# A change to a kernel

A Trainium2 kernel in raw Bass for eight cores. Each change is traced through the code before it is run; then its result is given, and at the end why.

## The inputs

From the reference program:

~~~python
kernel_name = 'mk_conv_seq_d4_conv_nchw512_r4_8c0bff'
~~~

The reference program's inputs, by name, type and shape, before any split over the cores:

~~~text
x: float32 [16, 128, 16, 16]
L0_conv_lpu_w: float32 [128, 1, 3, 3]
L0_conv_qkv_w: float32 [384, 128]
L0_conv_out_w: float32 [128, 128]
L0_conv_cpb_w1: float32 [128, 2]
L0_conv_cpb_w2: float32 [16, 128]
L0_conv_logits_scale: float32 [16, 1, 1]
L0_conv_gamma1: float32 [128]
L0_conv_beta1: float32 [128]
L0_conv_gamma2: float32 [128]
L0_conv_beta2: float32 [128]
L0_conv_pw1_w: float32 [512, 128]
L0_conv_dw_w: float32 [512, 1, 3, 3]
L0_conv_pw2_w: float32 [128, 512]
L0_conv_sr_scale: float32 []
L0_conv_sr_bias: float32 []
L0_conv_rs1: float32 [128]
L0_conv_rs2: float32 [128]
L1_conv_w1s: float32 [32, 128, 1, 1]
L1_conv_w1a: float32 [32, 32, 1, 1]
L1_conv_w2s: float32 [32, 32, 3, 3]
L1_conv_w2a: float32 [32, 32, 3, 3]
L1_conv_w3s: float32 [128, 32, 1, 1]
L1_conv_w3a: float32 [128, 128, 1, 1]
L1_conv_g1: float32 [32]
L1_conv_b1: float32 [32]
L1_conv_m1: float32 [32]
L1_conv_v1: float32 [32]
L1_conv_g2: float32 [32]
L1_conv_b2: float32 [32]
L1_conv_m2: float32 [32]
L1_conv_v2: float32 [32]
L1_conv_g3: float32 [128]
L1_conv_b3: float32 [128]
L1_conv_m3: float32 [128]
L1_conv_v3: float32 [128]
L2_conv_q1_w: float32 [64, 128]
L2_conv_q1_b: float32 [64]
L2_conv_bn1_g: float32 [64]
L2_conv_bn1_b: float32 [64]
L2_conv_bn1_m: float32 [64]
L2_conv_bn1_v: float32 [64]
L2_conv_q2_w: float32 [32, 64]
L2_conv_q2_b: float32 [32]
L2_conv_bn2_g: float32 [32]
L2_conv_bn2_b: float32 [32]
L2_conv_bn2_m: float32 [32]
L2_conv_bn2_v: float32 [32]
L2_conv_p1_w: float32 [64, 64]
L2_conv_p1_b: float32 [64]
L2_conv_fus_w: float32 [128, 128, 3, 3]
L2_conv_fus_b: float32 [128]
L2_conv_bn3_g: float32 [128]
L2_conv_bn3_b: float32 [128]
L2_conv_bn3_m: float32 [128]
L2_conv_bn3_v: float32 [128]
L2_conv_gamma: float32 [1]
L3_conv_Wq: float32 [128, 128]
L3_conv_bq: float32 [128]
L3_conv_Wk: float32 [128, 128]
L3_conv_bk: float32 [128]
L3_conv_Wv: float32 [128, 128]
L3_conv_bv: float32 [128]
L3_conv_Wo: float32 [128, 128]
L3_conv_bo: float32 [128]
~~~

## The kernel

This version passes the check below. Parts that the changes do not touch are left out, as marked.

~~~python
import math
from contextlib import ExitStack
import numpy as np
import concourse.bass as bass
from concourse import mybir
F32 = mybir.dt.float32
BF16 = mybir.dt.bfloat16
I32 = mybir.dt.int32
ALU = mybir.AluOpType
ACT = mybir.ActivationFunctionType
AX = mybir.AxisListType
CORES = 8
IMAGES, C, H, W = 16, 128, 16, 16
B = IMAGES // CORES
PX = H * W
NPX = B * PX
# ... lines 17 to 35 left out
P1 = 32
GR = 4
OS = P1 // GR
C2, C4 = C // 2, C // 4
TXW = C2 + C + C4
EW = C + C4
KX = 3
LN_EPS, BN_EPS, NORM_MIN = 8e-8, 1e-5, 1e-12
ROOT2 = float(np.float32(math.sqrt(2.0)))
PAR = ["lpu"] * TAPS + ["g1", "b1", "g2", "b2", "rs1", "rs2", "srs", "srb", "ls"] \
    + ["v"] * 6 + ["g"] * 6 + ["m"] * 6 + ["b"] * 6 + ["cb"] * 6 + ["p1b", "gamma", "bq", "bk", "bo", "bv"]
COL = {name: PAR.index(name) for name in PAR}
BNS = 6
RAWW = P1 + KX * P1 + C
ACT_OS = (1, 4, 6)
ACT_OUT = {o for i, o in enumerate(P1 * j + k for k in range(P1) for j in range(GR)) if i * 13 % 32 < 13}
PACKS = {
    "early": [("par", len(PAR)), ("ident", C), ("cw2", NH)],
    "attn": [("wqkv", 3 * C), ("same_head", C), ("headmask", HG), ("raw", RAWW)],
    "ffn": [("wo", C), ("pw1", HID), ("dwc", HC * TAPS), ("pw2", HC * C)],
    "adder": [("w1a", OS), ("w2a", TAPS * OS), ("w3a", C), ("sel8", OS * P1), ("sel32", 2 * P1 - 1), ("half8", P1), ("half32", C), ("fold", C)],
    "late": [("q1", C2), ("fus", TAPS * C), ("l3", 4 * C)],
}
WIDTH = {pack: sum(n for _, n in parts) for pack, parts in PACKS.items()}
INPUTS = {"x": (B, C, PX), "cpb": (2, C + CPB), "mask": (C - WT, 2 * PAIR + NH * WT), "dw": (len(DENSE[0]) * TAPS * C,), "narrow": (C2, KX * C4 + C2), **{p: (C, n) for p, n in WIDTH.items()}}
class Chain:
    def __init__(self, eng, sem):
        self.eng, self.sem, self.n = eng, sem, 0
    def mark(self, ins):
        self.n += 1
        ins.then_inc(self.sem, 1)
        return self.n
    def wait(self, n=None):
        self.eng.wait_ge(self.sem, self.n if n is None else n)
# ... lines 70 to 72 left out
def build(nc, dram, out):
    ctx = ExitStack()
    with ctx:
        def sb(name, shape, dt=F32):
            return ctx.enter_context(nc.sbuf_tensor(name, shape, dt))
        def sem(name):
            return ctx.enter_context(nc.semaphore(name))
# ... lines 80 to 86 left out
        par, ident, cw2 = part["par"], part["ident"], part["cw2"]
# ... lines 88 to 99 left out
        narrow = sb("narrow", [C2, KX * C4 + C2])
        q2, p1 = narrow[:, 0:KX * C4], narrow[:, KX * C4:KX * C4 + C2]
# ... lines 102 to 104 left out
        zeros = sb("zeros", [C, NPX], BF16)
# ... lines 106 to 110 left out
        shift1, shift2 = sb("shift1", [C, C]), sb("shift2", [KX * P1, KX, C])
# ... lines 112 to 116 left out
        bn_sd, bn_t, bn_scale, bn_bias, bn_nscale = (small[:, 6 * i:6 * i + 6] for i in range(5))
        lscale, eps_bn, eps_ln, one, y_bias, centre3, q_bias, o_bias, junk, mean_w = (small[:, 30 + i:31 + i] for i in range(10))
# ... lines 119 to 138 left out
        t1, t3 = sb("t1", [C, NPX]), sb("t3", [C, NPX])
        parts = sb("parts", [C, B, PX])
        a1x = sb("a1x", [KX * P1, B, PH, W])
        t2p = sb("t2p", [C, B, PH, PW])
        a2 = sb("a2", [P1, B, PX])
        DVE_SLOTS, ACT_SLOTS = 8, 6
        dve_slot = prob[:].rearrange("k b r p h i -> k (b r p h i)")[:, 0:DVE_SLOTS * NPX].rearrange("p (s n) -> p s n", s=DVE_SLOTS)
# ... lines 146 to 156 stand in the diff
        x5 = sb("x5", [C, B, PX])
        q_s, k_s, vw = qn, kn, xw
        low3, sum4, rec4 = sb("low3", [C, B, 2]), sb("sum4", [C, B, 2]), sb("rec4", [C, B, 2])
        pix, pix_t = (t[:].rearrange("p b (h n) -> p b h n", h=2) for t in (qk_sq, rnorm))
        result = sb("result", [C, B, PX])
        PB = ctx.enter_context(nc.psum_tensor("PB", [C, 8, NPX], F32))
        early_in, cpb_in, attn_in, ffn_in, dw_in, adder_in, late_in, narrow_in, tab_out, pos_in, mask_in, stored = (
            sem(n) for n in ("early_in", "cpb_in", "attn_in", "ffn_in", "dw_in", "adder_in", "late_in", "narrow_in", "tab_out", "pos_in", "mask_in", "stored"))
        x_in = [sem(f"x_in{b}") for b in range(B)]
        dve_own, act_own, pool_own = sem("dve_own"), sem("act_own"), sem("pool_own")
        zeroed, ls_dve, diag_dve, diag_act, gate_pe, gate_dve, tab_pe, tab_act, ident_pool, sd_act, halves_dve, pw2_act, pw2_pool, pw2_dve, ffw_pool, b2_pe, b2_act, \
            wvo_pe, wvo_act, maskl_pool, zeros_pool = (sem(n) for n in (
                "zeroed", "ls_dve", "diag_dve", "diag_act", "gate_pe", "gate_dve", "tab_pe", "tab_act", "ident_pool", "sd_act", "halves_dve", "pw2_act", "pw2_pool", "pw2_dve",
                "ffw_pool", "b2_pe", "b2_act", "wvo_pe", "wvo_act", "maskl_pool", "zeros_pool"))
        ls_act, t3_act, xw_pool, raw2_dve, wide_pool, x4p_pool, py2_pool = (sem(n) for n in ("ls_act", "t3_act", "xw_pool", "raw2_dve", "wide_pool", "x4p_pool", "py2_pool"))
        pad_act, lpu_pe, x1_act, x1_dve, qk_pe, v_pe, sq_act, nrm_pe, nrm_act, kn_dve, qbd_dve, qn_dve, qbd_act, vbd_act, score_pe, top_dve, sub_pe, exp_act, \
            prob_dve, pv_pe, ot_act, ot_dve, mean_dve, proj_pe = (sem(n) for n in (
                "pad_act", "lpu_pe", "x1_act", "x1_dve", "qk_pe", "v_pe", "sq_act", "nrm_pe", "nrm_act", "kn_dve", "qbd_dve", "qn_dve", "qbd_act", "vbd_act", "score_pe",
                "top_dve", "sub_pe", "exp_act", "prob_dve", "pv_pe", "ot_act", "ot_dve", "mean_dve", "proj_pe"))
        lsq_act, var_pe, sd1_act, res_act, x2_dve, hid_pe, hid_act, dense_pe, prod_act, sum_pool, h2_act, h2_dve, h23_act, y_pe = (sem(n) for n in (
            "lsq_act", "var_pe", "sd1_act", "res_act", "x2_dve", "hid_pe", "hid_act", "dense_pe", "prod_act", "sum_pool", "h2_act", "h2_dve", "h23_act", "y_pe"))
        rec1_dve, rep1_pe, lnt1_act, rec2_dve, rep2_pe, lnt2_act = (sem(n) for n in ("rec1_dve", "rep1_pe", "lnt1_act", "rec2_dve", "rep2_pe", "lnt2_act"))
        ysq_act, yvar_pe, ysd_act, yres_act, x3_dve = (sem(n) for n in ("ysq_act", "yvar_pe", "ysd_act", "yres_act", "x3_dve"))
        c1_pe, t1_act, t1_dve, acc1_pe, parts_dve, fold1_pe, a1_act, edge_dve, c2_pe, t2_act, t2_dve, acc2_pe, fold2_pe, a2_act, c3_pe, t3_dve, acc3_pe, sum3_dve, x4_act = (
# ... lines 181 to 190 stand in the diff
            return par[0:n, COL[name] + k:COL[name] + k + 1]
        def bn(ap, k, lo=0, hi=C):
            return ap[lo:hi, k:k + 1]
        def inside(t, b):
            return t[:, b, 1:1 + H, 1:1 + W]
        def shifted(t, b, tap):
            return t[:, b, tap // KX:tap // KX + H, tap % KX:tap % KX + W]
        def rows(ap):
            return ap.rearrange("p (y x) -> p y x", y=H)
        def window_pair(b, p):
            base = x1[:, b, :]
            return bass.AP(base.tensor, base.offset + p * WS * W + SHIFT, [list(base.ap[0]), [WS, 2], [W, WS], [1, WS]])
        def bank(b, k):
# ... lines 204 to 209 stand in the diff
            + [(3, 0, P1 * j + k) for k in range(P1) for j in range(GR)]
        VECTOR, SCALAR = range(2)
        def engine(layer, u):
            return SCALAR if (u in ACT_OUT if layer == 3 else u in ACT_OS) else VECTOR
        count = [0, 0]
        numbered = []
# ... lines 216 to 223 left out
        def _(sp):
            for b in range(B):
                sp.dma_start(x_raw[:, b], dram["x"][b]).then_inc(x_in[b], 16)
            sp.dma_start(tiles["attn"][:, :], dram["attn"]).then_inc(attn_in, 16)
# ... lines 228 to 237 left out
            sp.dma_start(narrow[:, :], dram["narrow"]).then_inc(narrow_in, 16)
# ... lines 239 to 243 left out
        def _(pool):
# ... lines 245 to 251 left out
            pool.tensor_copy(ident_b[:, :], ident).then_inc(ident_pool, 1)
            pool.tensor_scalar(bias_keys[0:WT].rearrange("k p (w i) -> k (p w) i", w=2), ident[0:WT, 0:WT].unsqueeze(1).to_broadcast([WT, 4, WT]), 16.0, None, ALU.mult).then_inc(ident_pool, 1)
# ... lines 254 to 257 left out
                else:
                    pool.wait_ge(x1_dve, 1)
                for p in range(2):
                    pool.tensor_copy(xw[:, b, p].rearrange("p (w y x) -> p w y x", w=2, y=WS), window_pair(b, p)).then_inc(xw_pool, 1)
            pool.wait_ge(attn_in, 16)
            pool.wait_ge(ls_act, 1)
            pool.tensor_scalar(maskl, headmask, lscale, None, ALU.mult).then_inc(maskl_pool, 1)
            for t in (x2p, hid, a1x, t2p, x4p, py2):
                pool.memset(t[:], 0.0).then_inc(zeroed, 1)
            pool.wait_ge(ffn_in, 16)
            pool.wait_ge(dw_in, 16)
            own.link(pool.tensor_scalar(ffw[:, :, CENTRE], ffw[:, :, CENTRE], 1.0, None, ALU.add))
            for m in DENSE[0]:
                pool.tensor_tensor(ffw[:, m], ffw[:, m], pw1[:, C * m:C * m + C].unsqueeze(1).to_broadcast([C, TAPS, C]), ALU.mult).then_inc(ffw_pool, 1)
            pool.wait_ge(pw2_act, HC + 1)
            for m in range(HC):
                own.mark(pool.tensor_scalar(pw2m[:, m], pw2[:, m], pw2_mean[:, m:m + 1], None, ALU.subtract))
            own.wait()
            pool.tensor_scalar(pw2c[:], pw2m[:], col("srs"), None, ALU.mult).then_inc(pw2_pool, 1)
            pool.tensor_scalar(wo_mean[:, :], wo, 1.0 / C, None, ALU.mult).then_inc(pw2_pool, 1)
            pool.wait_ge(raw2_dve, 1)
            pool.tensor_copy(shift1[:, :].rearrange("p (g o) -> p g o", g=GR), raw2[:, 0:P1].unsqueeze(1).to_broadcast([C, GR, P1])).then_inc(wide_pool, 1)
            for g in range(GR):
                pool.tensor_copy(shift2[:, :, P1 * g:P1 * g + P1], raw2[0:KX * P1, P1:P1 + KX * P1].rearrange("p (t o) -> p t o", t=KX)).then_inc(wide_pool, 1)
            pool.tensor_scalar(q_bias, col("bq"), float(C) ** -0.5, None, ALU.mult).then_inc(ffw_pool, 1)
            for b in range(B):
                for k in range(1, TAPS):
                    pool.wait_ge(prod_act, TAPS * b + k + 1)
                    acc = conv[:, SPARSE[b + 1] - 1]
                    own.link(pool.tensor_tensor(acc, products[:, b, k], acc if k > 1 else products[:, b, 0], ALU.add))
                pool.sem_inc(sum_pool, 1)
            for b in range(B):
                pool.wait_ge(x4_act, b + 1)
                pool.tensor_copy(inside(x4p, b), rows(x4[:, b])).then_inc(x4p_pool, 1)
            pool.wait_ge(x4p_pool, B)
            for b in range(B):
                pool.wait_ge(py2_act, b + 1)
                for k in range(KX):
                    if b + k:
                        pool.wait_ge(py2_pool, KX * b + k)
                    lo, at = C4 * k, 2 + PW + 1 - k
                    dst = py2[lo:lo + C4, b, at:at + H * PW].rearrange("p (y x) -> p y x", x=PW)[:, :, 0:W]
                    pool.tensor_copy(dst, rows(py2_row[lo:lo + C4, b])).then_inc(py2_pool, 1)
        @block.scalar
        def _(act):
# ... lines 303 to 306 left out
            act.activation(lscale, lscale, ACT.Exp).then_inc(ls_act, 1)
            for t in DIAG_ACT:
                act.activation(diag[:, t], ident, ACT.Copy, scale=col("lpu", t)).then_inc(diag_act, 1)
            act.wait_ge(x_in[0], 16)
            act.wait_ge(zeroed, 1)
            act.copy(inside(xp, 0), rows(x_raw[:, 0])).then_inc(pad_act, 1)
# ... lines 313 to 317 left out
            act.activation(bn_sd, par[:, COL["v"]:COL["v"] + BNS], ACT.Sqrt, bias=eps_bn).then_inc(sd_act, 1)
            act.wait_ge(lpu_pe, 1)
            act.copy(x1[:, 0, 0:PX], PB[:, 0, 0:PX]).then_inc(x1_act, 1)
            act.copy(x1[:, 0, PX:PX + SHIFT], PB[:, 0, 0:SHIFT]).then_inc(x1_act, 1)
# ... lines 322 to 327 left out
            act.activation(junk, junk, ACT.Exp)
            act.wait_ge(zeroed, 7)
            act.wait_ge(maskl_pool, 1)
            def half_masks(b):
                act.wait_ge(qn_dve, b + 1)
                for h in range(2):
                    act.activation(qbd[:, b, h], qn[:, b], ACT.Copy, scale=maskl[:, h:h + 1]).then_inc(qbd_act, 1)
            def values(b):
                act.wait_ge(v_pe, b + 1)
                for p in range(2):
                    base = vbd[:, 2 * b + p]
                    dst = bass.AP(base.tensor, base.offset, [list(base.ap[0]), [HG * P1, RG], [P1 + HD, HG], [1, HD]])
                    act.copy(dst, PB[:, 6 + b, C * p:C * p + C].rearrange("k (r h d) -> k r h d", r=RG, h=HG)).then_inc(vbd_act, 1)
            def exps(b):
                for r in range(RG):
                    act.wait_ge(sub_pe, RG * b + r + 1)
                    act.activation(prob[:, b, r].rearrange("k p h i -> k (p h i)"), bank(b, r), ACT.Exp).then_inc(exp_act, 1)
            def residual(b):
                act.activation(res[:, b], x1[:, b, 0:PX], ACT.Identity, bias=col("b1"), scale=col("rs1")).then_inc(res_act, 1)
# ... lines 347 to 357 left out
            for m in range(HC):
                act.activation(pw2m[:, m], pw2[:, m], ACT.Copy, scale=1.0 / C, accum_out=pw2_mean[:, m:m + 1]).then_inc(pw2_act, 1)
            act.activation(centre3, dwc[:, 3, CENTRE:CENTRE + 1], ACT.Identity, bias=one).then_inc(pw2_act, 1)
# ... lines 361 to 363 left out
            reorder(act.copy, 0, 0).then_inc(ot_act, 1)
            act.activation(junk, junk, ACT.Sqrt)
            def norm1(b):
# ... lines 367 to 369 left out
                act.activation(ln_r[:, b], bank(b, 0)[:, 0:2], ACT.Sqrt, bias=eps_ln).then_inc(sd1_act, 1)
                act.activation(normed[:, b], bank(b, 3)[:, 0:PX], ACT.Copy, scale=col("g1")).then_inc(lnt1_act, 1)
            def hidden(b):
                for i, m in enumerate((*DEPTH[b], HC - 1)):
                    act.wait_ge(hid_pe, SPARSE[b] + i + 1)
                    act.copy(inside(hid, SPARSE[b] + i), rows(bank(b, m)[:, 0:PX])).then_inc(hid_act, 1)
                act.wait_ge(hid_act, SPARSE[b + 1])
                act.wait_ge(pw2_act, HC + 1)
            def chunk3(b, some):
                for k in some:
                    t = taps[k]
                    act.activation(products[:, b, k], shifted(hid, SPARSE[b + 1] - 1, t), ACT.Copy, scale=dwc[:, 3, t:t + 1] if k else centre3).then_inc(prod_act, 1)
            def residual2(b):
                act.wait_ge(x2_dve, b + 1)
                act.activation(rows(res[:, b]), inside(x2p, b), ACT.Identity, bias=col("b2"), scale=col("rs2")).then_inc(yres_act, 1)
            def squared_relu(src, m, b, done):
                own.link(act.activation(h2[:, m, b], src, ACT.Relu))
                act.activation(h2[:, m, b], h2[:, m, b], ACT.Square).then_inc(done, 1)
            def norm2(b):
                act.wait_ge(y_pe, b + 1)
                act.activation(ln_sq[:, b], bank(b, 2)[:, 0:PX], ACT.Square, bias=y_bias).then_inc(ysq_act, 1)
                act.wait_ge(yvar_pe, b + 1)
                act.activation(ln_r[:, b], bank(b, 1)[:, 0:2], ACT.Sqrt, bias=eps_ln).then_inc(ysd_act, 1)
                act.activation(normed[:, b], bank(b, 2)[:, 0:PX], ACT.Identity, bias=y_bias).then_inc(lnt2_act, 1)
            norm1(0)
            act.wait_ge(pv_pe, 4)
            reorder(act.copy, 1, 0).then_inc(ot_act, 1)
# ... lines 397 to 410 left out
            act.copy(y_bias, PB[:, 3, NPX - 1:NPX]).then_inc(b2_act, 1)
# ... lines 412 to 415 left out
            act.copy(wvo[:, :], PB[:, 7, 0:C]).then_inc(wvo_act, 1)
            act.activation(o_bias, PB[:, 7, C:C + 1], ACT.Identity, bias=col("bo")).then_inc(wvo_act, 1)
            act.wait_ge(sum_pool, 2)
            squared_relu(conv[:, SPARSE[2] - 1].rearrange("p y x -> p (y x)"), 3, 1, h23_act)
            def distance(src, bias, i):
# ... lines 421 to 425 left out
                act.activation(slot[:, 0:PX] if len(src.shape) == 2 else slot, src, ACT.Abs, bias=bias, scale=0.5).then_inc(unit_act, 1)
# ... lines 427 to 429 left out
            def first_relu(b):
                act.wait_ge(fold1_pe, b + 1)
                act.activation(a1x[:, b, 1:1 + H], rows(PB[0:KX * P1, 4 * b + 1, 0:PX]), ACT.Relu, bias=bn(bn_bias, 0, 0, KX * P1),
                               scale=bn(bn_nscale, 0, 0, KX * P1)).then_inc(a1_act, 1)
            act.wait_ge(c1_pe, 1)
            act.copy(t1[:, 0:PX], bank(0, 0)[:, 0:PX]).then_inc(t1_act, 1)
# ... lines 436 to 441 left out
            act.copy(inside(t2p, 0), rows(bank(0, 2)[:, 0:PX])).then_inc(t2_act, 1)
# ... lines 443 to 447 left out
            for tap, os, i in layer_units(2, SCALAR):
                distance(t2p[:, :, tap // KX:tap // KX + H, tap % KX:tap % KX + W], n2a[:, tap * OS + os:tap * OS + os + 1], i)
            act.activation(junk, junk, ACT.Exp)
            for b in range(B):
                act.wait_ge(fold2_pe, b + 1)
                act.activation(a2[:, b], PB[0:P1, 5 + b, 0:PX], ACT.Relu, bias=bn(bn_bias, 1, 0, P1), scale=bn(bn_nscale, 1, 0, P1)).then_inc(a2_act, 1)
            act.wait_ge(c3_pe, 1)
            act.copy(t3[:, 0:PX], PB[:, 0, 0:PX]).then_inc(t3_act, 1)
            act.wait_ge(t3_dve, 1)
            for _, o, i in layer_units(3, SCALAR):
                distance(PB[:, 0:B, 0:PX], n3a[:, o:o + 1], i)
            for b in range(B):
                act.wait_ge(sum3_dve, b + 1)
# ... lines 461 to 479 stand in the diff
            for b in range(B):
                act.wait_ge(fus_pe, b + 1)
                act.activation(x5[:, b], PB[:, 4 * b + 2, 0:PX], ACT.Relu, bias=bn(bn_bias, 5), scale=bn(bn_scale, 5)).then_inc(x5_act, 1)
            for b in range(B):
                act.wait_ge(qk3_pe, b + 1)
                act.activation(q_s[:, b], PB[:, 4 * b, 0:PX], ACT.Identity, bias=q_bias, scale=float(C) ** -0.5).then_inc(q3_act, 1)
            for b in range(B):
                act.wait_ge(low3_dve, b + 1)
                for h in range(2):
                    act.activation(pix[:, b, h], PB[:, 4 * b + 1, PX * h:PX * h + PX], ACT.Exp, bias=low3[:, b, h:h + 1], accum_out=sum4[:, b, h:h + 1]).then_inc(exp3_act, 1)
            for b in range(B):
                act.wait_ge(turn3_pe, b + 1)
                act.copy(pix_t[:, b, 0], PB[:, 4 * b + 3, 0:PX]).then_inc(pt_act, 1)
        @block.vector
        def _(dve):
            own = Chain(dve, dve_own)
            dve.wait_ge(early_in, 16)
            dve.tensor_scalar(lscale, col("ls"), math.log(100.0), None, ALU.min).then_inc(ls_dve, 1)
            dve.scalar_tensor_tensor(diag[:, CENTRE], ident, col("lpu", CENTRE), ident, ALU.mult, ALU.add).then_inc(diag_dve, 1)
            for t in range(TAPS):
                if t != CENTRE and t not in DIAG_ACT:
                    dve.tensor_scalar(diag[:, t], ident, col("lpu", t), None, ALU.mult).then_inc(diag_dve, 1)
            dve.wait_ge(gate_pe, 1)
            own.link(dve.tensor_scalar(gate[:, :], PB[:, 7, 0:CPB], 3.0, 0.0, ALU.add, ALU.max))
            own.link(dve.tensor_scalar(gate[:, :], gate[:, :], 6.0, 1.0 / 6.0, ALU.min, ALU.mult))
            dve.tensor_tensor(gate[:, :], gate[:, :], PB[:, 7, 0:CPB], ALU.mult).then_inc(gate_dve, 1)
# ... lines 506 to 509 left out
            for k, t in enumerate(taps):
                tap = shifted(xp, 1, t)
                own.link(dve.scalar_tensor_tensor(acc, tap, col("lpu", t), acc if k else tap, ALU.mult, ALU.add))
# ... lines 513 to 515 left out
            own.link(dve.tensor_scalar(mag[:, :], mag[:, :], 1e-8, None, ALU.add))
            own.link(dve.tensor_scalar(exp2[:, :].bitcast(I32), mag[:, :].bitcast(I32), 0x7F800000, None, ALU.bitwise_and))
            own.link(dve.scalar_tensor_tensor(up[:, :], exp2[:, :], ROOT2, mag[:, :], ALU.mult, ALU.is_lt))
            own.link(dve.scalar_tensor_tensor(up[:, :], up[:, :], 1.0, exp2[:, :], ALU.add, ALU.mult))
            own.link(dve.tensor_scalar(mag[:, :], raw, 0.0, None, ALU.is_gt))
            own.link(dve.scalar_tensor_tensor(mag[:, :], raw, 0.0, mag[:, :], ALU.is_lt, ALU.subtract))
            dve.scalar_tensor_tensor(raw2[:, :], up[:, :], -1.0, mag[:, :], ALU.mult, ALU.mult).then_inc(raw2_dve, 1)
            dve.wait_ge(sd_act, 1)
            own.link(dve.reciprocal(bn_t, bn_sd))
            own.mark(dve.tensor_tensor(bn_scale, par[:, COL["g"]:COL["g"] + BNS], bn_t, ALU.mult))
            own.link(dve.tensor_tensor(bn_bias, par[:, COL["cb"]:COL["cb"] + BNS], par[:, COL["m"]:COL["m"] + BNS], ALU.subtract))
            own.mark(dve.tensor_scalar(bn_nscale, bn_scale, -2.0, None, ALU.mult))
            own.link(dve.tensor_tensor(bn_bias, bn_bias, bn_scale, ALU.mult))
            own.link(dve.tensor_tensor(bn_bias, bn_bias, par[:, COL["b"]:COL["b"] + BNS], ALU.add))
            def normalise(b):
                dve.wait_ge(nrm_act, b + 1)
                own.link(dve.reciprocal(rnorm[:, b], rnorm[:, b]))
                dve.scalar_tensor_tensor(qn[:, b], rnorm[:, b, 0:PX], 1.0 / NORM_MIN, PB[:, 4 + b, 0:PX], ALU.min, ALU.mult).then_inc(qn_dve, 1)
                dve.scalar_tensor_tensor(kn[:, b], rnorm[:, b, PX:2 * PX], 1.0 / NORM_MIN, PB[:, 4 + b, PX:2 * PX], ALU.min, ALU.mult).then_inc(kn_dve, 1)
                dve.wait_ge(maskl_pool, 1)
                dve.wait_ge(qn_dve, b + 1)
                for h in range(2, HG):
                    dve.tensor_scalar(qbd[:, b, h], qn[:, b], maskl[:, h:h + 1], None, ALU.mult).then_inc(qbd_dve, 1)
            normalise(0)
            normalise(1)
            def maximum(b, p):
                dve.wait_ge(score_pe, b + 1)
                dve.tensor_reduce(top[:, b, p], by_head(b, p).rearrange("k r (h i) -> k i r h", h=HG), AX.XY, ALU.max, negate=True).then_inc(top_dve, 1)
            def head_reciprocal(b):
                for s in range(2):
                    dve.wait_ge(exp_act, RG * b + 2 * s + 2)
                    for p in range(2):
                        own.mark(dve.tensor_reduce(half_sum[:, b, s, WT * p:WT * p + WT], prob[:, b, 2 * s:2 * s + 2, p].rearrange("k r h i -> k i r h"), AX.XY, ALU.add))
                own.wait()
                own.link(dve.tensor_tensor(rsum[:, b], half_sum[:, b, 0], half_sum[:, b, 1], ALU.add))
                own.link(dve.reciprocal(rsum[:, b], rsum[:, b]))
            def probabilities(b, pairs):
                dve.wait_ge(exp_act, RG * b + RG)
                for p in pairs:
                    part = prob[:, b, :, p]
                    dve.tensor_tensor(part, part, rsum[:, b, WT * p:WT * p + WT].unsqueeze(1).unsqueeze(1).to_broadcast([PAIR, RG, HG, WT]), ALU.mult).then_inc(prob_dve, 1)
            def reorder(b):
# ... lines 558 to 562 left out
                dve.tensor_reduce(ot_sum[:, b], ot[:, b].rearrange("c (n e) -> c e n", e=2), AX.X, ALU.add, negate=True).then_inc(mean_dve, 1)
# ... lines 564 to 566 left out
            def norm1_end(b):
                dve.wait_ge(rep1_pe, b + 1)
                dve.wait_ge(lnt1_act, b + 1)
                own.link(dve.tensor_tensor(normed[:, b], normed[:, b], bank(b, 0)[:, 0:PX], ALU.mult))
                dve.wait_ge(res_act, b + 1)
                dve.wait_ge(zeroed, 8)
                dve.tensor_tensor(inside(x2p, b), rows(normed[:, b]), rows(res[:, b]), ALU.add).then_inc(x2_dve, 1)
            def depthwise(b, some):
                dve.wait_ge(hid_act, SPARSE[b] + len(DEPTH[b]))
                for k in some:
                    for i, m in enumerate(DEPTH[b]):
# ... lines 578 to 580 left out
                        own.mark(dve.scalar_tensor_tensor(acc, tap, dwc[:, m, taps[k]:taps[k] + 1], acc if k else tap, ALU.mult, ALU.add))
                if TAPS - 1 in some:
                    own.wait()
                    for i, m in enumerate(DEPTH[b]):
                        acc = conv[:, SPARSE[b] + i]
                        dve.scalar_tensor_tensor(rows(h2[:, m, b]), acc, 0.0, acc, ALU.max, ALU.mult).then_inc(h2_dve, 1)
# ... lines 587 to 589 left out
            def norm2_end(b):
                dve.wait_ge(rep2_pe, b + 1)
                dve.wait_ge(lnt2_act, b + 1)
                own.link(dve.tensor_tensor(normed[:, b], normed[:, b], bank(b, 1)[:, 0:PX], ALU.mult))
                dve.wait_ge(yres_act, b + 1)
                dve.scalar_tensor_tensor(x3[:, b], normed[:, b], col("g2"), res[:, b], ALU.mult, ALU.add).then_inc(x3_dve, 1)
# ... lines 596 to 598 left out
            for minus, w in ((n1a, w1a), (n2a, w2a), (n3a, w3a)):
                own.mark(dve.tensor_scalar(minus[:, :], w, -0.5, None, ALU.mult))
            own.link(dve.tensor_reduce(w2_sum[:, :], w2a.rearrange("p (t s) -> p s t", t=TAPS), AX.X, ALU.add))
            for half_w, w in ((half_w1, w1a), (half_w2, w2_sum[:, :])):
                own.mark(dve.tensor_tensor(half_w[:, :].rearrange("p (g s) -> p g s", g=GR), half8.rearrange("p (g s) -> p g s", g=GR),
                                           w.unsqueeze(1).to_broadcast([C, GR, OS]), ALU.mult))
            own.mark(dve.tensor_tensor(half_w3[:, :], half32, w3a, ALU.mult))
            own.link(dve.tensor_reduce(shift3_sum[:, :], raw2[0:P1, P1 + KX * P1:RAWW], AX.X, ALU.add))
            own.link(dve.tensor_scalar(half_t3[:, :], half32[0:P1], shift3_sum[:, :], None, ALU.mult))
# ... lines 608 to 614 left out
            dve.tensor_reduce(pw2_sum[:, :], pw2m[:].rearrange("p m o -> p o m"), AX.X, ALU.add).then_inc(pw2_dve, 1)
# ... lines 616 to 621 left out
            reorder(1)
            depthwise(0, range(0, DEPTH_CUTS[0]))
            norm1(1)
            depthwise(0, range(*DEPTH_CUTS))
            norm1_end(1)
            depthwise(0, range(DEPTH_CUTS[1], TAPS))
# ... lines 628 to 633 stand in the diff
                slot = dve_slot[:, i % DVE_SLOTS]
                slot = slot.rearrange("p (b y x) -> p b y x", b=B, y=H) if len(src.shape) == 4 else slot
                dve.tensor_scalar(slot[:, 0:PX] if len(src.shape) == 2 and src.shape[-1] == PX else slot, src, w, None, ALU.max).then_inc(unit_dve, 1)
            def first_units(b):
                for _, os, i in layer_units(1, VECTOR, b):
                    distance(t1[:, PX * b:PX * b + PX], w1a[:, os:os + 1], i)
# ... lines 640 to 662 left out
            for tap, os, i in layer_units(2, VECTOR):
                distance(t2p[:, :, tap // KX:tap // KX + H, tap % KX:tap % KX + W], w2a[:, tap * OS + os:tap * OS + os + 1], i)
# ... lines 665 to 668 left out
            dve.tensor_copy(t3[:, PX:2 * PX], PB[:, 1, 0:PX]).then_inc(t3_dve, 1)
            dve.wait_ge(t3_dve, 1)
            dve.wait_ge(t3_act, 1)
            for _, o, i in layer_units(3, VECTOR):
                distance(t3[:, :], w3a[:, o:o + 1], i)
            dve.wait_ge(acc3_pe, 1)
# ... lines 675 to 688 stand in the diff
                dve.tensor_scalar(attn[:, b], attn[:, b], erec[:, b:b + 1], col("gamma"), ALU.mult, ALU.mult).then_inc(attn_dve, 1)
            for b in range(B):
                dve.wait_ge(qk3_pe, b + 1)
                dve.tensor_scalar(k_s[:, b], PB[:, 4 * b + 2, 0:PX], col("bk"), None, ALU.add).then_inc(k3_dve, 1)
                dve.wait_ge(vw_pe, b + 1)
                dve.tensor_copy(vw[:, b].rearrange("p h c -> p (h c)"), PB[:, 4 * b + 3, 0:2 * C]).then_inc(vw_dve, 1)
            for b in range(B):
                dve.wait_ge(score3_pe, b + 1)
                dve.tensor_reduce(low3[:, b], PB[:, 4 * b + 1].rearrange("p (h n) -> p h n", h=2), AX.X, ALU.max, negate=True).then_inc(low3_dve, 1)
            for b in range(B):
                dve.wait_ge(exp3_act, 2 * b + 2)
                own.link(dve.reciprocal(rec4[:, b], sum4[:, b]))
                for h in range(2):
                    dve.tensor_scalar(pix[:, b, h], pix[:, b, h], rec4[:, b, h:h + 1], None, ALU.mult).then_inc(pix_dve, 1)
# ... lines 703 to 706 left out
            for b in range(B):
                dve.wait_ge(out3_pe, b + 1)
                dve.scalar_tensor_tensor(result[:, b], PB[:, 4 * b + 2, 0:PX], o_bias, x5[:, b], ALU.add, ALU.add).then_inc(res_dve, 1)
        @block.tensor
        def _(pe):
            mm = pe.matmul
            def keep_warm(k, count, held=False):
                for _ in range(count):
                    mm(PB[:, k], zeros[:, 0:C], zeros[:, :], start=not held, stop=not held, skip_group_check=True)
            pe.wait_ge(zeros_pool, 1)
            keep_warm(0, 9)
# ... lines 718 to 748 left out
            def biases(b, r):
                for p in range(2):
                    mm(bank(b, r)[:, 256 * p:256 * p + 256], bias_keys[:, p], posraw[:, 256 * r:256 * r + 256], start=p == 0, stop=False, skip_group_check=True)
            def score(b):
# ... lines 753 to 755 left out
                for p in range(2):
                    for r in range(RG):
                        for half in range(2):
                            lo, at = P1 * r, C * p + WT * half
                            ins = mm(PB[WT * half:WT * half + WT, 4 * b + r, 256 * p:256 * p + 256], kn[lo:lo + P1, b, at:at + WT], qbd[lo:lo + P1, b, :, at:at + WT],
                                     start=False, stop=False, tile_position=(lo, WT * half), skip_group_check=True)
                ins.then_inc(score_pe, 1)
            def less_maximum(b):
                pe.wait_ge(top_dve, 2 * b + 2)
                for r in range(RG):
                    mm(bank(b, r), ident_b[:, :], top[:, b].unsqueeze(2).to_broadcast([PAIR, 2, HG, WT]), start=False, stop=False, skip_group_check=True).then_inc(sub_pe, 1)
            def attend(b, p):
# ... lines 768 to 770 left out
                for h in range(HG):
                    for r in range(RG):
                        for half in range(2):
                            keys = slice(WT * half, WT * half + WT)
                            ins = mm(PB[P1 * r:P1 * r + P1, 4 * b + 1 + half, WT * p:WT * p + WT], vbd[keys, g, r, h], prob[keys, b, r, p, h],
                                     start=h == 0, stop=h == HG - 1, tile_position=(WT * half, P1 * r), skip_group_check=True)
                ins.then_inc(pv_pe, 1)
            def project(b):
                pe.wait_ge(ot_act, b + 1)
                pe.wait_ge(ot_dve, b + 1)
                for e in range(2):
                    mm(bank(b, 3)[:, C * e:C * e + C], ot[:, b, e::2], wo, start=e == 0, stop=False, skip_group_check=True)
                pe.wait_ge(mean_dve, b + 1)
                pe.wait_ge(pw2_pool, 2)
                for e in range(2):
                    ins = mm(bank(b, 3)[:, C * e:C * e + C], ot_sum[:, b, e:e + 1].to_broadcast([C, C]), wo_mean[:, :], start=False, stop=e == 1, skip_group_check=True)
# ... lines 787 to 792 left out
            def spread(b, k, ready, done):
                pe.wait_ge(ready, b + 1)
                for h in range(2):
                    ins = mm(bank(b, k)[:, C * h:C * h + C], ln_r[:, b, h:h + 1].to_broadcast([C, C]), ident, start=True, stop=True)
                ins.then_inc(done, 1)
            pe.wait_ge(x1_act, 2)
            keep_warm(0, 3)
# ... lines 800 to 818 left out
            keep_warm(3, 2)
            less_maximum(1)
            attend(0, 1)
            keep_warm(3, 8)
            project(0)
            keep_warm(1, 1)
# ... lines 825 to 832 left out
            def dense(b, m, some):
                pe.wait_ge(ffw_pool, len(DENSE[0]))
                for t in some:
                    ins = mm(bank(b, m)[:, 0:PX], ffw[:, m, t], shifted(x2p, b, t), start=t == 0, stop=t == TAPS - 1, skip_group_check=True)
# ... lines 837 to 851 left out
            keep_warm(0, 1)
# ... lines 853 to 859 left out
            dense(1, 0, range(TAPS))
            keep_warm(2, 3)
            pe.wait_ge(hid_act, SPARSE[1])
            pe.wait_ge(pw2_dve, 1)
            mm(PB[:, 3, NPX - 1:NPX], pw2_sum[:, :], col("srb"), start=True, stop=True).then_inc(b2_pe, 1)
            chunks = range(HC)
# ... lines 866 to 871 stand in the diff
            mm(PB[:, 7, C:C + 1], l3[:, 3 * C:4 * C], col("bv"), start=True, stop=True).then_inc(wvo_pe, 1)
            pe.wait_ge(wvo_act, 2)
            second(1, chunks[0:-1])
            shift3 = raw2[0:P1, P1 + KX * P1:RAWW]
            ones = one.to_broadcast([C, NPX])
            started = set()
            def add(where, g, sel, src, n=NPX):
                lo, first = P1 * g, (where, g) not in started
                started.add((where, g))
                return mm(PB[lo:lo + P1, where, 0:n], sel, src, start=first, stop=False, tile_position=(0, lo), skip_group_check=True)
            def gather(layer, b=None):
                for k, (l, tap, u, on, i) in enumerate(v for v in numbered if v[0] == layer and (b is None or v[1] == b)):
                    pe.wait_ge(unit_act if on else unit_dve, i + 1)
                    slot = act_slot[:, i % ACT_SLOTS] if on else dve_slot[:, i % DVE_SLOTS]
                    if l == 3:
                        j = u // P1
                        ins = mm(PB[P1 * j:P1 * j + P1, 3], sel32[:, P1 - 1 - u % P1:2 * P1 - 1 - u % P1], slot, start=False, stop=False,
                                 tile_position=(0, P1 * j), skip_group_check=True)
                    elif l == 2:
                        ins = add(4, k % GR, sel8[:, u], slot)
                    else:
                        ins = add(4 * b + 3, k % GR, sel8[:, u], slot[:, 0:PX], PX)
# ... lines 894 to 897 left out
            def first_layer(b):
                pe.wait_ge(t1_act if b == 0 else t1_dve, 1)
                add(4 * b + 3, 0, half8, t1[:, PX * b:PX * b + PX], PX)
                add(4 * b + 3, 1, half_w1[:, :], ones[:, 0:PX], PX)
# ... lines 902 to 905 left out
            def fold_first(b):
                pe.wait_ge(parts_dve, b + 1)
                for dx in range(KX):
                    at, src = max(0, 1 - dx), max(0, dx - 1)
                    n = W - abs(dx - 1)
                    ins = mm(rows(PB[P1 * dx:P1 * dx + P1, 4 * b + 1, 0:PX])[:, :, at:at + n], fold[:, 0:P1], rows(parts[:, b])[:, :, src:src + n], start=True, stop=True,
                             tile_position=(0, P1 * dx), skip_group_check=True)
                ins.then_inc(fold1_pe, 1)
            def shift_second(b):
                pe.wait_ge(edge_dve, 2 * b + 2)
                for dy in range(KX):
                    ins = mm(bank(b, 2)[:, 0:PX], shift2[:, dy], a1x[:, b, dy:dy + H], start=dy == 0, stop=dy == KX - 1)
                ins.then_inc(c2_pe, 1)
            pe.wait_ge(wide_pool, 1 + GR)
# ... lines 920 to 925 stand in the diff
            variance(1, 1, ysq_act, yvar_pe)
            fold_first(0)
            spread(1, 1, rec2_dve, rep2_pe)
            keep_warm(0, 4)
            shift_second(0)
            shift_first(1)
            first_layer(1)
            keep_warm(0, 2)
            fold_first(1)
            shift_second(1)
            add(4, 3, half_w2[:, :], ones)
            mm(PB[:, 3], half_w3[:, :], ones, start=True, stop=False, skip_group_check=True)
            keep_warm(0, 1)
            pe.wait_ge(t2_act, 1)
            pe.wait_ge(t2_dve, 1)
            for t in range(TAPS):
                add(4, t % GR, half8, t2p[:, :, t // KX:t // KX + H, t % KX:t % KX + W])
# ... lines 943 to 952 left out
            mm(PB[:, 3], half_t3[:, :], a2[:].rearrange("p b n -> p (b n)"), start=False, stop=False, skip_group_check=True)
# ... lines 954 to 957 left out
            pe.wait_ge(narrow_in, 16)
            def own_taps(b, some):
                for t in some:
                    mm(PB[:, 4 * b + 2, 0:PX], fus[:, t], shifted(x4p, b, t), start=t == 0, stop=False, skip_group_check=True)
            for b in range(B):
                pe.wait_ge(x4_act, b + 1)
# ... lines 964 to 1008 stand in the diff
                for dy in range(KX):
                    src = py2[:, b, 2 + PW * dy:2 + PW * dy + H * PW].rearrange("p (y x) -> p y x", x=PW)[:, :, 0:W]
                    ins = mm(PB[:, 4 * b + 2, 0:PX], gw[:, b, C * dy:C * dy + C], src, start=False, stop=dy == KX - 1, skip_group_check=True)
                ins.then_inc(fus_pe, 1)
            pe.wait_ge(wvo_act, 2)
            for b in range(B):
                pe.wait_ge(x5_act, b + 1)
# ... lines 1016 to 1018 left out
                for h in range(2):
                    ins = mm(PB[:, 4 * b + 3, C * h:C * h + C], x5[:, b, C * h:C * h + C], wvo[:, :], start=True, stop=True)
                ins.then_inc(vw_pe, 1)
            for b in range(B):
                pe.wait_ge(q3_act, b + 1)
                pe.wait_ge(k3_dve, b + 1)
# ... lines 1025 to 1030 stand in the diff
                    pe.wait_ge(pix_dve, 2 * b + h + 1)
                    for k in range(2):
                        ins = pe.transpose(PB[:, 4 * b + 3 * (1 - k), C * h:C * h + C], pix[:, b, h, C * k:C * k + C], ident)
                ins.then_inc(turn3_pe, 1)
            for b in range(B):
                pe.wait_ge(pt_act, b + 1)
# ... lines 1037 to 1040 left out
def layout(a):
# ... lines 1042 to 1051 left out
    one = lambda v: np.broadcast_to(np.ravel(v), (C,))
# ... lines 1053 to 1061 left out
    w2s = np.concatenate([l1("w2s").transpose(3, 1, 2, 0).reshape(KX * P1, KX * P1), np.zeros((P1, KX * P1), np.float32)])
# ... lines 1063 to 1087 left out
    got = {
        "par": np.stack(cols, 1), "ident": eye, "cw2": l0("cpb_w2").T,
# ... lines 1090 to 1098 left out
    return {**packs, "mask": np.concatenate([keys.reshape(C - WT, 2 * PAIR), queries.reshape(C - WT, NH * WT)], 1), "cpb": np.concatenate([l0("cpb_w1").T, tab.T], 1), "dw": l0("dw_w").reshape(HC, C, TAPS)[list(DENSE[0])].transpose(0, 2, 1).ravel(),
            "narrow": np.concatenate([np.tile(l2("q2_w").T, (1, KX)), l2("p1_w").T], 1)}
# ... lines 1101 to 1112 left out
~~~

## The check

Each version is built for the chip and then run in the instruction-level simulator with its race detector on. The run must end, and the outputs must be finite and agree with the reference within bounds. A version can fail by a data race, a semaphore race, a deadlock, NaN or inf, wrong values, a read of memory that it has not written, or a refusal by the build. The simulator fills memory that was never written with NaN and refuses most reads of bytes that still belong to an earlier tile.

## Change 1, to the kernel above

~~~diff
--- before.py
+++ after.py
@@ -146,11 +146,12 @@
         act_slot = products[:].rearrange("p b t y x -> p (b t y x)")[:, 0:ACT_SLOTS * NPX].rearrange("p (s n) -> p s n", s=ACT_SLOTS)
         sum3 = sb("sum3", [C, B, PX])
         x4, x4p = sb("x4", [C, B, PX]), sb("x4p", [C, B, PH, PW])
-        py1 = sb("py1", [C2, B, PX])
+        py1 = sb("py1", [C2 + 1, B, PX])
+        mix = sb("mix", [C2 + 1, C2 + C4])
         py2_row = sb("py2_row", [KX * C4, B, PX])
         py2 = sb("py2", [KX * C4, B, PH * PW + 4])
         tx = sb("tx", [C, B, 2, TXW])
-        e_in, e_out = sb("e_in", [C2, B, EW]), sb("e_out", [C2, B, EW])
+        e_out = sb("e_out", [C2, B, EW])
         low, esum, erec = sb("low", [C, B]), sb("esum", [C, B]), sb("erec", [C, B])
         attn = sb("attention", [C, B, C4])
         gw = sb("gw", [KX * C4, B, KX * C])
@@ -181,10 +182,10 @@
             sem(n) for n in ("c1_pe", "t1_act", "t1_dve", "acc1_pe", "parts_dve", "fold1_pe", "a1_act", "edge_dve", "c2_pe", "t2_act", "t2_dve", "acc2_pe", "fold2_pe", "a2_act",
                              "c3_pe", "t3_dve", "acc3_pe", "sum3_dve", "x4_act"))
         unit_dve, unit_act, used_dve, used_act = (sem(n) for n in ("unit_dve", "unit_act", "used_dve", "used_act"))
-        q1_pe, py1_act, q2_pe, py2_act, turn1_pe, tx1_dve, turn2_pe, tx2_act, energy_pe, ein_dve, p1_pe, eout_act, fine_pe, low_dve, exp2_act, attn_dve, gw_pe, gw_act, \
-            fus_pe, x5_act = (sem(n) for n in (
-                "q1_pe", "py1_act", "q2_pe", "py2_act", "turn1_pe", "tx1_dve", "turn2_pe", "tx2_act", "energy_pe", "ein_dve", "p1_pe", "eout_act", "fine_pe", "low_dve",
-                "exp2_act", "attn_dve", "gw_pe", "gw_act", "fus_pe", "x5_act"))
+        q1_pe, py1_act, fold_pe, mix_dve, q2_pe, py2_act, turn_pe, tx_dve, mixed_pe, mixed_dve, mixed_act, energy_pe, eout_dve, eout_act, fine_pe, low_dve, exp2_act, \
+            attn_dve, gw_pe, gw_act, fus_pe, x5_act = (sem(n) for n in (
+                "q1_pe", "py1_act", "fold_pe", "mix_dve", "q2_pe", "py2_act", "turn_pe", "tx_dve", "mixed_pe", "mixed_dve", "mixed_act", "energy_pe", "eout_dve",
+                "eout_act", "fine_pe", "low_dve", "exp2_act", "attn_dve", "gw_pe", "gw_act", "fus_pe", "x5_act"))
         qk3_pe, vw_pe, q3_act, k3_dve, vw_dve, score3_pe, low3_dve, exp3_act, pix_dve, turn3_pe, pt_act, pt_dve, out3_pe, res_dve = (sem(n) for n in (
             "qk3_pe", "vw_pe", "q3_act", "k3_dve", "vw_dve", "score3_pe", "low3_dve", "exp3_act", "pix_dve", "turn3_pe", "pt_act", "pt_dve", "out3_pe", "res_dve"))
         def col(name, k=0, n=C):
@@ -204,6 +205,12 @@
             return PB[:, 4 * b + k]
         def by_head(b, p):
             return PB[:, 4 * b:4 * b + 4, 256 * p:256 * p + 256]
+        def mixed(b):
+            return PB[:, 4 * b + 3, 0:2 * (C2 + C4)].rearrange("p (h n) -> p h n", h=2)
+        def energy(b):
+            return PB[0:C2, 4 * b + 3, PX:PX + EW]
+        def fine(b):
+            return PB[:, 4 * b + 3, NPX - C4:NPX]
         taps = [CENTRE] + [t for t in range(TAPS) if t != CENTRE]
         DIAG_ACT = (1, 3, 5, 7)
         units = [(1, b, os) for b in range(B) for os in range(OS)] + [(2, t, os) for t in range(TAPS) for os in range(OS)] \
@@ -461,19 +468,18 @@
                 act.activation(x4[:, b], sum3[:, b], ACT.Relu, bias=bn(bn_bias, 2)).then_inc(x4_act, 1)
             for b in range(B):
                 act.wait_ge(q1_pe, b + 1)
-                act.activation(py1[:, b], PB[0:C2, 4 * b, 0:PX], ACT.Relu, bias=bn(bn_bias, 3, 0, C2), scale=bn(bn_scale, 3, 0, C2)).then_inc(py1_act, 1)
+                act.activation(py1[0:C2, b], PB[0:C2, 4 * b, 0:PX], ACT.Relu, bias=bn(bn_bias, 3, 0, C2), scale=bn(bn_scale, 3, 0, C2)).then_inc(py1_act, 1)
+            act.wait_ge(mixed_pe, 2)
+            act.copy(tx[:, 1, :, 0:C2], mixed(1)[:, :, 0:C2]).then_inc(mixed_act, 1)
+            act.activation(tx[:, 1, :, C2 + C:TXW], mixed(1)[:, :, C2:C2 + C4], ACT.Relu).then_inc(mixed_act, 1)
             for b in range(B):
                 act.wait_ge(q2_pe, b + 1)
                 act.activation(py2_row[:, b], PB[0:KX * C4, 4 * b, PX:2 * PX], ACT.Relu, bias=bn(bn_bias, 4, 0, KX * C4), scale=bn(bn_scale, 4, 0, KX * C4)).then_inc(py2_act, 1)
-            for b in range(B):
-                act.wait_ge(turn2_pe, b + 1)
-                act.copy(tx[:, b, :, C2 + C:TXW], PB[:, 4 * b + 3, 0:2 * C4].rearrange("p (h n) -> p h n", h=2)).then_inc(tx2_act, 1)
-            for b in range(B):
-                act.wait_ge(p1_pe, b + 1)
-                act.activation(e_out[:, b], PB[0:C2, 4 * b, EW:2 * EW], ACT.Identity, bias=col("p1b", 0, C2)).then_inc(eout_act, 1)
+            act.wait_ge(energy_pe, 2)
+            act.activation(e_out[:, 1], energy(1), ACT.Identity, bias=col("p1b", 0, C2)).then_inc(eout_act, 1)
             for b in range(B):
                 act.wait_ge(low_dve, b + 1)
-                act.activation(attn[:, b], PB[:, 4 * b, 2 * EW:2 * EW + C4], ACT.Exp, bias=low[:, b:b + 1], scale=-1.0, accum_out=esum[:, b:b + 1]).then_inc(exp2_act, 1)
+                act.activation(attn[:, b], fine(b), ACT.Exp, bias=low[:, b:b + 1], scale=-1.0, accum_out=esum[:, b:b + 1]).then_inc(exp2_act, 1)
             for b in range(B):
                 act.wait_ge(gw_pe, b + 1)
                 act.copy(gw[:, b], PB[0:KX * C4, 4 * b + 1, 0:KX * C]).then_inc(gw_act, 1)
@@ -628,6 +634,13 @@
             depthwise(1, range(TAPS))
             norm2(0)
             norm2_end(0)
+            dve.wait_ge(narrow_in, 16)
+            dve.memset(py1[C2:C2 + 1], 1.0).then_inc(mix_dve, 1)
+            dve.memset(mix[C2:C2 + 1, 0:C2], 0.0).then_inc(mix_dve, 1)
+            dve.tensor_copy(mix[0:C2, 0:C2], p1).then_inc(mix_dve, 1)
+            dve.wait_ge(fold_pe, 1)
+            dve.tensor_tensor(mix[0:C2, C2:C2 + C4], q2[:, 0:C4], PB[0:C2, 0, PX:PX + C4], ALU.mult).then_inc(mix_dve, 1)
+            dve.tensor_copy(mix[C2:C2 + 1, C2:C2 + C4], PB[C2:C2 + 1, 0, PX:PX + C4]).then_inc(mix_dve, 1)
             def distance(src, w, i):
                 if i >= DVE_SLOTS:
                     dve.wait_ge(used_dve, i - DVE_SLOTS + 1)
@@ -675,14 +688,16 @@
             for b in range(B):
                 dve.scalar_tensor_tensor(sum3[:, b], PB[:, 3, PX * b:PX * b + PX], bn(bn_nscale, 2), x3[:, b], ALU.mult, ALU.add).then_inc(sum3_dve, 1)
             for b in range(B):
-                dve.wait_ge(turn1_pe, b + 1)
-                dve.tensor_copy(tx[:, b, :, 0:C2 + C], PB[:, 4 * b + 1, 0:2 * TXW].rearrange("p (h n) -> p h n", h=2)[:, :, 0:C2 + C]).then_inc(tx1_dve, 1)
-            for b in range(B):
-                dve.wait_ge(energy_pe, b + 1)
-                dve.tensor_copy(e_in[:, b], PB[0:C2, 4 * b, 0:EW]).then_inc(ein_dve, 1)
+                dve.wait_ge(turn_pe, b + 1)
+                dve.tensor_copy(tx[:, b, :, C2:C2 + C], PB[:, 4 * b + 1, 0:2 * C].rearrange("p (h n) -> p h n", h=2)).then_inc(tx_dve, 1)
+            dve.wait_ge(mixed_pe, 1)
+            dve.tensor_copy(tx[:, 0, :, 0:C2], mixed(0)[:, :, 0:C2]).then_inc(mixed_dve, 1)
+            dve.tensor_scalar(tx[:, 0, :, C2 + C:TXW], mixed(0)[:, :, C2:C2 + C4], 0.0, None, ALU.max).then_inc(mixed_dve, 1)
+            dve.wait_ge(energy_pe, 1)
+            dve.tensor_scalar(e_out[:, 0], energy(0), col("p1b", 0, C2), None, ALU.add).then_inc(eout_dve, 1)
             for b in range(B):
                 dve.wait_ge(fine_pe, b + 1)
-                dve.tensor_reduce(low[:, b:b + 1], PB[:, 4 * b, 2 * EW:2 * EW + C4], AX.X, ALU.min).then_inc(low_dve, 1)
+                dve.tensor_reduce(low[:, b:b + 1], fine(b), AX.X, ALU.min).then_inc(low_dve, 1)
             for b in range(B):
                 dve.wait_ge(exp2_act, b + 1)
                 own.link(dve.reciprocal(erec[:, b:b + 1], esum[:, b:b + 1]))
@@ -866,6 +881,9 @@
             second(0, chunks)
             variance(0, 1, ysq_act, yvar_pe)
             spread(0, 1, rec2_dve, rep2_pe)
+            mm(PB[0:C2, 0, PX:PX + C4], bn(bn_scale, 4, 0, C4).to_broadcast([C4, C2]), ident[0:C4, 0:C4], start=True, stop=True, tile_position=(0, 0))
+            mm(PB[C2:C2 + P1, 0, PX:PX + C4], bn(bn_bias, 4, 0, C4).to_broadcast([C4, P1]), ident[0:C4, 0:C4], start=True, stop=True, tile_position=(0, C2),
+               skip_group_check=True).then_inc(fold_pe, 1)
             pe.wait_ge(late_in, 16)
             pe.wait_ge(hid_act, SPARSE[2])
             mm(PB[:, 7, 0:C], l3[:, 2 * C:3 * C], l3[:, 3 * C:4 * C], start=True, stop=True)
@@ -920,6 +938,7 @@
             pe.wait_ge(halves_dve, 1)
             pe.wait_ge(adder_in, 16)
             pe.wait_ge(b2_act, 1)
+            pe.wait_ge(mix_dve, 5)
             shift_first(0)
             second(1, chunks[-1:])
             first_layer(0)
@@ -964,45 +983,35 @@
                 mm(PB[0:C2, 4 * b, 0:PX], q1, x4[:, b], start=True, stop=True).then_inc(q1_pe, 1)
             for b in range(B):
                 for h in range(2):
-                    pe.transpose(PB[:, 4 * b + 1, TXW * h + C2:TXW * h + C2 + C], x4[:, b, C * h:C * h + C], ident)
+                    ins = pe.transpose(PB[:, 4 * b + 1, C * h:C * h + C], x4[:, b, C * h:C * h + C], ident)
+                ins.then_inc(turn_pe, 1)
+            for b in range(B):
+                pe.wait_ge(py1_act, b + 1)
+                for h in range(2):
+                    ins = mm(mixed(b)[:, h], py1[:, b, C * h:C * h + C], mix[:, :], start=True, stop=True, skip_group_check=True)
+                ins.then_inc(mixed_pe, 1)
+            for b in range(B):
+                mm(PB[0:KX * C4, 4 * b, PX:2 * PX], q2, py1[0:C2, b], start=True, stop=True).then_inc(q2_pe, 1)
+            for b in range(B):
+                pe.wait_ge(tx_dve, b + 1)
+                pe.wait_ge(mixed_dve if b == 0 else mixed_act, 2)
+                for h in range(2):
+                    ins = mm(energy(b), tx[:, b, h, 0:C2], tx[:, b, h, C2:TXW], start=h == 0, stop=h == 1)
+                ins.then_inc(energy_pe, 1)
             pe.wait_ge(x4p_pool, 1)
             own_taps(0, range(0, 2))
             for b in range(B):
-                pe.wait_ge(py1_act, b + 1)
-                mm(PB[0:KX * C4, 4 * b, PX:2 * PX], q2, py1[:, b], start=True, stop=True).then_inc(q2_pe, 1)
-                for h in range(2):
-                    ins = pe.transpose(PB[:, 4 * b + 1, TXW * h:TXW * h + C2], py1[:, b, C * h:C * h + C], ident[0:C2, 0:C2])
-                ins.then_inc(turn1_pe, 1)
-            own_taps(0, range(2, 4))
-            for b in range(B):
-                pe.wait_ge(py2_act, b + 1)
-                for h in range(2):
-                    ins = pe.transpose(PB[:, 4 * b + 3, C4 * h:C4 * h + C4], py2_row[0:C4, b, C * h:C * h + C], ident[0:C4, 0:C4])
-                ins.then_inc(turn2_pe, 1)
-            own_taps(0, range(4, 6))
-            for b in range(B):
-                pe.wait_ge(tx1_dve, b + 1)
-                pe.wait_ge(tx2_act, b + 1)
-                for h in range(2):
-                    ins = mm(PB[0:C2, 4 * b, 0:EW], tx[:, b, h, 0:C2], tx[:, b, h, C2:TXW], start=h == 0, stop=h == 1)
-                ins.then_inc(energy_pe, 1)
-            own_taps(0, range(6, 8))
-            for b in range(B):
-                pe.wait_ge(ein_dve, b + 1)
-                mm(PB[0:C2, 4 * b, EW:2 * EW], p1, e_in[:, b], start=True, stop=True).then_inc(p1_pe, 1)
-            own_taps(0, range(8, 9))
-            pe.wait_ge(x4p_pool, B)
-            own_taps(1, range(0, 1))
-            for b in range(B):
-                pe.wait_ge(eout_act, b + 1)
-                mm(PB[:, 4 * b, 2 * EW:2 * EW + C4], e_out[:, b, 0:C], e_out[:, b, C:EW], start=True, stop=True).then_inc(fine_pe, 1)
-            own_taps(1, range(1, 6))
+                pe.wait_ge(eout_dve if b == 0 else eout_act, 1)
+                mm(fine(b), e_out[:, b, 0:C], e_out[:, b, C:EW], start=True, stop=True).then_inc(fine_pe, 1)
+            own_taps(0, range(2, 6))
             for b in range(B):
                 pe.wait_ge(attn_dve, b + 1)
                 for s in range(KX):
                     ins = mm(PB[C4 * s:C4 * s + C4, 4 * b + 1, 0:KX * C], attn[:, b], fus[:, s::KX], start=True, stop=True, tile_position=(0, C4 * s), skip_group_check=True)
                 ins.then_inc(gw_pe, 1)
-            own_taps(1, range(6, 9))
+            own_taps(0, range(6, 9))
+            pe.wait_ge(x4p_pool, B)
+            own_taps(1, range(0, 9))
             pe.wait_ge(py2_pool, KX * B)
             for b in range(B):
                 pe.wait_ge(gw_act, b + 1)
@@ -1025,6 +1034,7 @@
                 for h in range(2):
                     ins = mm(PB[:, 4 * b + 1, PX * h:PX * h + PX], q_s[:, b, C * h:C * h + C], k_s[:, b], start=True, stop=True)
                 ins.then_inc(score3_pe, 1)
+            keep_warm(2, 6)
             for b in range(B):
                 pe.wait_ge(vw_dve, b + 1)
                 for h in range(2):
~~~

### Trace

1. The hunks in order.
   - Buffers: `py1` grows to [65, 2, 256], `mix` [65, 96] is new, `e_in` goes.
   - Semaphores: a new list.
   - Views: `mixed`, `energy` and `fine`, all in bank 4b+3.
   - ACT: `py1[0:C2]`, image 1's mixed copies, `e_out[:, 1]`, exp from `fine(b)`.
   - DVE: five writes into `py1`/`mix` before layer 1, later `tx`, `e_out[:, 0]`, `low`.
   - PE: two fold matmuls into bank 0 and a wait on `mix_dve` 5; then the x4 to attention chain is reordered; last, `keep_warm(2, 6)`.

2. Names, counts and space. The target list holds 22 names (q1_pe to x5_act) and the string tuple holds the same 22 in the same order. The old list had 20. The printed semaphores total about 153, under the 256 on the core, of which some are reserved. `mix` costs 384 B per partition and `e_in` gave back 2·160·4 = 1280 B, so space shrinks.

3. The fold matmuls. `bn(bn_scale, 4, 0, C4).to_broadcast([C4, C2])` is [32, 64] against `ident[0:C4, 0:C4]`, so out[m, n] = scale[n] on partitions 0-63. The second gives bias[n] on partitions 64-95 at `tile_position=(0, C2)`. Both outputs start where their column tile says, and both operands start at partition 0. Quadrants 0-1 and 2 are separate zero regions, so the second start does not touch the first.
   Are bn_scale and bn_bias complete? DVE wrote them under `own.link`, which waits for the chain before later DVE work. PE has since waited on later DVE results such as `top_dve` and `mean_dve`. Ordered.

4. Is bank 0 free when the folds write? Among its earlier readers are `norm1(0)` and `norm1_end(0)`; PE has passed `pe.wait_ge(hid_act, SPARSE[1])`. Dense results of image 0 are squared into h2 before `second(0, chunks)` can use them; `second`'s own waits are left out. ACT's `norm2(0)` uses banks 1 and 2.
   DVE reads bank 0 after `fold_pe` 1. TensorE matmuls finish in program order per the Trainium skill's TensorE page, so the increment on the second covers the first. The next printed PE write to bank 0 is `shift_first(0)`, behind `mix_dve` 5. Between them the printed writes go to bank 7 and `second(1, ...)`. This place closes on the printed lines.

5. The DVE block. `mix_dve` increments: memset of py1[64], memset of mix[64, 0:64], copy of p1 (64×64), multiply into mix[0:64, 64:96], copy into mix[64, 64:96]. That is five, and all 65×96 words of `mix` are written. `narrow_in` 16 precedes the q2 and p1 reads. The multiply has one PSUM input only; start partitions 0 and 64 are quadrant starts.
   Can it deadlock? DVE reaches it after `norm2_end(0)`, which needs `rep2_pe` 1 from `spread(0, 1, ...)`, placed ahead of the folds on PE. PE's wait for 5 stands after them, and what DVE waits for (`fold_pe`) is already issued. `second(1, chunks[-1:])` comes later and gives DVE's block nothing it needs. No cycle.

6. Algebra. The old e_out was p1ᵀ·(Σ py1·[x4|py2]) + p1b. The new `mixed[pix, 0:64]` is Σ_k py1[k, pix]·p1[k, m] plus 1·0, and contracting over pixels gives the same product. Columns 64:96 give Σ py1·q2·scale + 1·bias, then max 0, which is py2 transposed; q2 is tiled three times, so its first 32 columns are the unshifted channels. tx columns: 0:64 p1 part, 64:192 x4, 192:224 py2, and TXW = 224. e_out has 160 columns, bias from `col("p1b", 0, C2)`. `fine` uses e_out[:, 0:128] and [128:160], as before.

7. Layout of bank 4b+3: mixed 0:192, energy 256:416, fine 480:512; none overlap and all lie in 2 KiB. `mm(energy(b), ...)` starts at h=0 and accumulates at h=1 with nothing else in the bank between. The starts of later groups clear bits, not data, and those groups need no older bits.

8. Bank 3 against the layer-3 sum. DVE's sum3 reads bank 3 for both images. PE has waited `x4_act` 2 in the q1 loop, hence sum3_dve 2, before any mixed write. Bank 7's last readers, wvo/o_bias and the first-layer parts, are behind `wvo_act` 2 and `parts_dve` 2 through `fold_first(1)`.

9. Traffic in banks 3 and 7, image 0: PE writes mixed(0), mixed_pe=1; DVE reads it twice; PE waits `mixed_dve` 2, writes energy(0); DVE reads at energy_pe 1; PE waits `eout_dve` 1, writes fine(0). Image 1: mixed_pe=2, two ACT reads, `mixed_act` 2, energy(1) in bank 7, ACT reads at energy_pe 2, `eout_act` 1, fine(1). Does DVE's read of energy(0) meet PE's energy(1)? Different banks. ACT's exp of fine(b) follows `low_dve` b+1, so DVE and ACT never share one of these banks.

10. tx for b=1 is written by DVE (columns 64:192) and ACT (others); PE waits `tx_dve` 2 and `mixed_act` 2. The transposes go to bank 4b+1, columns 0:256, matching DVE's read. gw overwrites banks 1 and 5 after `attn_dve`, later than those reads.

11. Removed waits. `py2_act` no longer holds PE directly. Who protects ACT's read of bank 4b columns 256:512 from qk3's write to bank 4b? PE waits `py2_pool` 6, and Pool's copies stand behind `py2_act` 2. q2 itself writes bank 4b after `py1_act` 2, so py1's reads of the same bank are finished. For own_taps, `x4p_pool` 1 and then `B` still precede images 0 and 1.

12. Queue cycles in the chain: ACT waits `mixed_pe` 2 before py2_row, and PE's mixed needs only `py1_act` 2, already issued. PE's energy(0) needs DVE only, energy(1) needs ACT's mixed copies, which precede ACT's wait on energy. All move forward.

13. `keep_warm(2, 6)` writes all of bank 2. Its readers were x5 (ACT) and k_s (DVE); PE has waited `k3_dve` 2, and x5 was needed for qk3. The result matmul into bank 2 comes later, its start flag in left-out lines; its old data was K values, so it already could not build on the bank. Zeros are finite.

14. No fault is found. The riskiest new access is DVE's read of the folded scale and bias in bank 0 beside PE's next write there; `pe.wait_ge(mix_dve, 5)` closes it. The forecast is that the check is passed, with residual doubt in the left-out PE helpers.

Verdict before the run: it passes the check (chance of passing: 87 in 100).

### Result

The version passed the check. It also gave the right result on a Trainium2 chip.

## Why change 1 passed

A near version failed with a data race:

~~~text
RaceCondition: Serialization hazard (Pool instruction with Q7 core 4 writing SBUF partitions 64-79 then Pool instruction with Q7 core 0 writing SBUF partitions 64-79): the earlier instruction is Pool instruction #26 and engine Pool is only synchronized with Pool instructions through #11 when the current instruction issues; two Q7 cores both reading, or both writing, the same 16 SBUF partitions at the same time can corrupt data and hang the Pool engine (seen on trn2 hardware). Make the Pool engine wait for the earlier instruction's completion before it issues the current one.
Earlier instruction:
[cut]
~~~

From that version to this one (the hunks that bear on the fault; 2 others are left out):

~~~diff
--- before.py
+++ after.py
@@ -272,5 +272,4 @@
             for t in (x2p, hid, a1x, t2p, x4p, py2):
                 pool.memset(t[:], 0.0).then_inc(zeroed, 1)
-            pool.memset(py1[C2:C2 + 1], 1.0).then_inc(ones_pool, 1)
             pool.wait_ge(ffn_in, 16)
             pool.wait_ge(dw_in, 16)
@@ -637,4 +636,5 @@
             norm2_end(0)
             dve.wait_ge(narrow_in, 16)
+            dve.memset(py1[C2:C2 + 1], 1.0).then_inc(mix_dve, 1)
             dve.memset(mix[C2:C2 + 1, 0:C2], 0.0).then_inc(mix_dve, 1)
             dve.tensor_copy(mix[0:C2, 0:C2], p1).then_inc(mix_dve, 1)
@@ -939,5 +939,5 @@
             pe.wait_ge(adder_in, 16)
             pe.wait_ge(b2_act, 1)
-            pe.wait_ge(mix_dve, 4)
+            pe.wait_ge(mix_dve, 5)
             shift_first(0)
             second(1, chunks[-1:])
~~~

The place that could most easily have broken is the new ones row, `py1[C2:C2 + 1]`, one row starting at partition 64. In this version the Vector engine fills it: `dve.memset(py1[C2:C2 + 1], 1.0).then_inc(mix_dve, 1)`. It is the first of five increments, and `pe.wait_ge(mix_dve, 5)` holds the tensor engine before any use of `py1` or `mix`.

The near version filled the row on Pool with `pool.memset(py1[C2:C2 + 1], 1.0)`, directly after the zeroing memsets in `for t in (x2p, hid, a1x, t2p, x4p, py2):`. The message shows core 4 and then core 0 on partitions 64-79, which fits the rule that Q7 cores are counted from the operand's start partition. For an operand starting at 0, core 4 writes 64-79; for the row, core 0 does. Two cores then write the same 16 partitions, and Pool was synchronized with itself only through #11 while the earlier instruction is #26. A different destination buffer does not help. The later instruction is the row memset: it starts at partition 64, and it is the Pool instruction that the diff removes. The message is cut before it names the earlier one; the printed order fits one of the zeroing memsets, which all start at partition 0 and cover 64-79 (128 partitions, or 96 for `a1x` and `py2`). The GPSIMD page of the Trainium skill agrees that consecutive Pool instructions are no barrier between cores. The message adds that this hazard was seen on trn2.

Moving the memset to the Vector engine removes the Pool instruction. This version also ran correctly on a chip; the near version on a chip is not run.

The trace in hindsight. The forecast was right. Step 5 decided it: it counts five `mix_dve` increments, the ones-row memset among them, and finds no cycle. One detail of step 3 is false: `bn_scale` is written under `own.mark`, not `own.link`; only the writes of `bn_bias` are under `own.link`. The conclusion of the step stands if the later `own.link` calls wait for the whole chain. Recounted: 22 names, 153 semaphores, 384 B against 1280 B, bank columns 0:192, 256:416 and 480:512.

Step 3 rested on the unprinted body of `own.link`; step 4 on the bodies of `second` and `shift_first`; step 13 on the unprinted start flag of the result matmul. The pass settles these doubts for the checker, and the correct chip result supports them for that run. The trace did not ask what the same memset would meet on Pool.

To carry over. When a change adds a Pool compute instruction whose operand starts at a partition other than 0, count the Q7 cores from that start and check that a wait or an explicit drain on Pool covers earlier Pool instructions in which a different core accessed the same 16 partitions in the same way (both reading, or both writing), even in another buffer.
